# A change to a kernel

A Trainium2 kernel in raw Bass. Each change is traced through the code before it is run; then its result is given, and at the end why.

## The inputs

From the reference program:

~~~python
kernel_name = 'mk_vit_tower_d4_tok_img768_r4_6240df'
~~~

The reference program's inputs, by name, type and shape:

~~~text
x: float32 [16, 96, 96, 3]
L0_tok_W: float32 [768, 192]
L0_tok_class_emb: float32 [1, 1, 192]
L0_tok_pos_emb: float32 [1, 37, 192]
L0_attn_w_qkv: float32 [576, 192]
L0_attn_w_proj: float32 [192, 192]
L0_attn_b_proj: float32 [192]
L0_ffn_W_qkv: float32 [576, 192]
L0_ffn_b_qkv: float32 [576]
L0_ffn_W_gate: float32 [8, 192]
L0_ffn_b_gate: float32 [8]
L0_ffn_A: float32 [8, 16, 192]
L0_ffn_B_lora: float32 [8, 576, 16]
L0_ffn_W_proj: float32 [192, 192]
L0_ffn_b_proj: float32 [192]
L1_attn_Wq: float32 [192, 192]
L1_attn_Wk: float32 [192, 192]
L1_attn_bk: float32 [192]
L1_attn_Wv: float32 [192, 192]
L1_attn_bv: float32 [192]
L1_attn_gq: float32 [192]
L1_attn_gk: float32 [192]
L1_attn_Wo: float32 [192, 192]
L1_attn_bo: float32 [192]
L1_ffn_gumbel_weights: float32 [3]
L1_ffn_n1l_g: float32 [192]
L1_ffn_n1l_b: float32 [192]
L1_ffn_n1s_g: float32 [192]
L1_ffn_n1s_b: float32 [192]
L1_ffn_w_qkv: float32 [192, 576]
L1_ffn_w_proj: float32 [192, 192]
L1_ffn_b_proj: float32 [192]
L1_ffn_n2l_g: float32 [192]
L1_ffn_n2l_b: float32 [192]
L1_ffn_n2s_g: float32 [192]
L1_ffn_n2s_b: float32 [192]
L1_ffn_w_fc1: float32 [192, 768]
L1_ffn_b_fc1: float32 [768]
L1_ffn_w_fc2: float32 [768, 192]
L1_ffn_b_fc2: float32 [192]
L2_attn_w_qkv: float32 [192, 576]
L2_attn_w_proj: float32 [192, 192]
L2_attn_b_proj: float32 [192]
L2_ffn_weight_t: int8 [192, 192]
L2_ffn_bias: float32 [192]
L3_attn_w_qkv: float32 [192, 576]
L3_attn_b_qkv: float32 [576]
L3_attn_ln_gamma: float32 [192]
L3_attn_ln_beta: float32 [192]
L3_ffn_W1: float32 [8, 192, 768]
L3_ffn_b1: float32 [8, 768]
L3_ffn_W2: float32 [8, 768, 192]
L3_ffn_b2: float32 [8, 192]
L3_ffn_Wr: float32 [192, 8]
L3_ffn_br: float32 [8]
~~~

## The kernel

This version passes the check below. Parts that the changes do not touch are left out, as marked.

~~~python
import concourse.bass as bass
from concourse import mybir
from contextlib import ExitStack
B, TOK, D, H = 16, 37, 192, 12
HD = D // H
PAIRS = B // 2
GAP = 64
ROWS = GAP + TOK
T = B * TOK
HALF = D // 2
HH = H // 2
NG, HG = 4, 3
GR = HG * TOK
Q8 = 8
QT = Q8 * TOK
OB = -(-QT // GR)
BLOCKS = 2 * OB
LAST = QT - (OB - 1) * GR
PATCH_K = 6
HID, MT = 768, 6
NE, RANK, TOPK = 8, 16, 2
EPS = 1e-5
LORA_SCALE = 2.0
ACT_SCALE, EFF_SCALE = 0.02, 0.02 * 0.01
ROUND = 1.5 * 2.0 ** 23
SCALE = HD ** -0.5
SEGS = [("A_qkv", 3 * D), ("A_proj", D), ("B_qkv", 3 * D), ("B_gate", NE), ("B_down", 128), ("B_proj", D),
        ("C_qkv", 3 * D), ("C_proj", D), ("D_qkv", 3 * D), ("D_proj", D), ("D_fc1", HID),
        ("E_qkv", 3 * D), ("E_proj", D), ("G_qkv", 3 * D)]
SEG_DRAM, WCOLS = {}, 0
# ... lines 31 to 33 left out
LATE = SEG_DRAM["E_qkv"]
SEG_AT = {_n: (SEG_DRAM[_n] % LATE, _w) for _n, _w in SEGS}
WSETS = 8
WSET = HID + HID // 2 + MT * D
TOK_AT = max(LATE, WCOLS - LATE)
BUP_AT = TOK_AT + PATCH_K * D
FC2_AT = BUP_AT + 3 * D
KEYS_AT = FC2_AT + MT * D
REP_AT = KEYS_AT + 2 * HH * T
ARENA = REP_AT + 4 * Q8 * GR
W_AT = WCOLS - LATE
assert W_AT + WSETS * WSET <= ARENA
LOADS = [("A_qkv", "A_proj"), ("B_qkv", "B_proj"), ("C_qkv", "C_proj"), ("D_qkv", "D_fc1"), ("E_qkv", "G_qkv")]
CONSTS = [("ident", 128), ("mask_k", HH), ("mask_v", HG * HD), ("mask_kv", HH * (HD + 1)),
          ("tri", NE * NE), ("expand", 128), ("m96", 2 * D), ("m64", 2 * D), ("c96", 2), ("c64", 2)]
CONST_AT, CCOLS = {}, 0
for _n, _w in CONSTS:
    CONST_AT[_n] = (CCOLS, _w)
    CCOLS += _w
PARAMS = [("n1l_g", 2), ("n1l_b", 2), ("n1s_g", 2), ("n1s_b", 2), ("n2l_g", 2), ("n2l_b", 2), ("n2s_g", 2),
          ("n2s_b", 2), ("gq", 2), ("gk", 2), ("b_fc1", MT), ("b_fc2", 2), ("b1", NE * MT), ("gumbel", 3), ("h_gate", 3 * NE),
          ("bias_q", D), ("gamma", D), ("beta", D), ("pos", D), ("cls", D)]
PARAM_AT, PCOLS = {}, 0
for _n, _w in PARAMS:
    PARAM_AT[_n] = (PCOLS, _w)
    PCOLS += _w
LINEAR, SOFTMAX, COLUMN, POLY = "linear", "softmax", "column", "poly"
ATT = [("A", LINEAR), ("B", SOFTMAX), ("C", COLUMN), ("D", SOFTMAX), ("E", POLY), ("G", SOFTMAX)]
KIND = dict(ATT)
P8 = PAIRS // 2
VW = H * (HD + 1)
ZEROED = 11
PIECES = [(0, 0, 96), (0, 96, GR), (1, 0, 64), (1, 64, LAST)]
def block_rows(b):
    return LAST if b % OB == OB - 1 else GR
def blocks_of(c):
    first = OB * (c // 2) + 2 * (c % 2)
    return range(first, min(first + 2, OB * (c // 2 + 1)))
TILE = 128
SPARE = (TOPK * T - TOPK) // TILE
TILES = NE + SPARE
DEEP = -(-T // TILE)
COLS = NE * DEEP + 1
LOADED_BY = {"A": "A_qkv", "B": "B_qkv", "C": "C_qkv", "D": "D_qkv", "E": "E_qkv"}
MLP_BR = [(0,), (0, 1, 2)]
KEEP = [D, D // 2, D // 3]
IDLE_T = {("B", 1): 11, ("D", 1): 8, ("F", 1): 25, ("G", 1): 9, ("H", 0): 10, ("H", 1): 12}
IDLE_R = 19
IDLE_O = {("B", 0): 12, ("C", 0): 12, ("C", 1): 15, ("G", 1): 14}
IDLE_CUM, IDLE_SLOT, IDLE_ROWS = 9, 6, 12
PHASES = ([("tok", "P")]
          + [("A", p) for p in ("T", "F", "M", "O", "Z", "P")]
          + [("B", p) for p in ("T", "G", "H", "F", "S", "W", "X", "O", "Z", "P")]
          + [("C", p) for p in ("T", "K", "R", "S", "W", "X", "N", "O", "Z", "P")]
          + [("D", p) for p in ("T", "F", "S", "W", "X", "O", "Z", "P")] + [("D2", p) for p in ("T", "U", "V", "P")]
          + [("E", p) for p in ("T", "F", "S", "W", "X", "O", "Z", "P")]
          + [("F", p) for p in ("T", "P")]
          + [("G", p) for p in ("T", "F", "S", "W", "X", "O", "Z", "P")] + [("G2", "P")]
          + [("H", p) for p in ("T", "G", "C")])
ORDER = ("01000010101101101010110010000101010101010010100110110111001010011011010101011001001010100110110110101001010100110110010111")
SCHEDULE, _at = [], [0, 0]
for _q in map(int, ORDER):
    SCHEDULE.append(PHASES[_at[_q]] + (_q,))
    _at[_q] += 1
assert _at == [len(PHASES)] * 2
assert [_q for _n, _p, _q in SCHEDULE if (_n, _p) == ("H", "C")] == [0, 1]
NEXT_LN = {("tok", "P"): "A", ("A", "P"): "B", ("B", "P"): "C", ("C", "P"): "D", ("D", "P"): "D2", ("D2", "P"): "E",
           ("E", "P"): "F", ("F", "P"): "G", ("G", "P"): "G2", ("G2", "P"): "H"}
def phase_jobs(n, ph, q):
    cs, ps = range(2 * q, 2 * q + 2), range(P8 * q, P8 * q + P8)
    kind = KIND.get(n)
    if n == "tok":
        return [("tokT", c) for c in cs] + [("tok", c) for c in cs]
    if ph == "T":
        return [("nT", n, q, s) for s in range(2)]
    if (n, ph) == ("A", "F"):
        return [("q", n, q, s) for s in range(2)] + [("kv", p) for p in ps]
    if (n, ph) == ("A", "M"):
        return [("kvm", c, par) for c in cs for par in range(2)]
    if ph == "Z":
        return [("oT", n, q, s) for s in range(2)]
    if (n, ph) == ("H", "G"):
        return [("gate", n, q)]
    if (n, ph) == ("H", "C"):
        return [("cum", q), ("eT", q)] + [("eb", c) for c in cs] + [("table",), ("count",)] * q
    if ph == "G":
        return [("gate", q), ("a", q)]
# ... lines 121 to 134 left out
    if ph == "U":
        return [("f1", q, br, m) for br in MLP_BR[q] for m in range(MT)]
    if ph == "V":
        return [("f2", q, s) for s in (1, 0)]
# ... lines 139 to 146 left out
def job_order():
    return [j for step in SCHEDULE for j in phase_jobs(*step)]
class Signal:
    def __init__(self, sem, events):
        self.sem, self.index, self.seen = sem, {e: i for i, e in enumerate(events)}, 0
    def inc(self, event):
        assert self.index[event] == self.seen, (event, self.seen)
        self.seen += 1
        return self.sem, 1
    def at(self, event):
        return self.sem, self.index[event] + 1
def build_tower(nc, patches, wpack, c128, consts, params, w8, b2e, w1, w2, out):
    F, FB = mybir.dt.float32, mybir.dt.bfloat16
    ALU, ACT, AX = mybir.AluOpType, mybir.ActivationFunctionType, mybir.AxisListType
    ctx = ExitStack()
    with ctx:
        def sb(name, shape, dt=F):
            return ctx.enter_context(nc.sbuf_tensor(name, shape, dt))
        def sem(name):
            return ctx.enter_context(nc.semaphore(name))
# ... lines 167 to 224 left out
        I32 = mybir.dt.int32
        blank = sb("blank_rows", [TILE, D])
        before = sb("before", [128, 128])
        every = sb("every", [128, 128])
        valid = sb("valid", [128, OB * NE])
        token = sb("token", [128, BLOCKS, TOPK])
        begins = sb("begins", [128, COLS + 1])
        lane = sb("lane", [128, TILE])
        spare_row = sb("spare_row", [128, 1])
        base = sb("region_base", [1, OB * NE])
# ... lines 235 to 240 left out
        depth = sb("depth", [128, OB * TOPK])
        hit = ar[:].rearrange("p c x -> p (c x)")[:, 0:BLOCKS * TOPK * TILE].rearrange("p (x s) -> p x s", s=TILE)
        entry = vblk_raw[:, 0:BLOCKS * TOPK * 3 * COLS].rearrange("p (x w c) -> p x w c", w=3, c=COLS)
        unused = sb("unused", [128, COLS])
# ... lines 245 to 253 left out
        etf = et_raw[:].rearrange("p q g t -> p (q g t)")
        xT = [etf[:, 2 * TILE * b:2 * TILE * (b + 1)].rearrange("p (k t) -> p k t", k=2) for b in range(2)]
        hT = [etf[:, 4 * TILE + MT * TILE * b:4 * TILE + MT * TILE * (b + 1)].rearrange("p (m t) -> p m t", t=TILE) for b in range(2)]
        wset = [arena[:, W_AT + WSET * b:W_AT + WSET * (b + 1)] for b in range(WSETS)]
        w1b = [x[:, 0:HID] for x in wset]
        w1h = [x[:, HID:HID + HID // 2] for x in wset]
        w2b = [x[:, HID + HID // 2:].rearrange("p (m d) -> p m d", d=D) for x in wset]
        flat = T * D // 128
        spread = xy[:].rearrange("p a b c d -> p (a b c d)")
        low_y, high_y, h_flat = (spread[:, flat * x:flat * x + flat] for x in range(3))
        eT = [x2[q][0:NE].rearrange("p c d -> p (c d)")[:, 0:QT] for q in range(2)]
        PS = [ctx.enter_context(nc.psum_tensor(f"bank{b}", [128, 512], F)) for b in range(8)]
        def w(name, k, a=0, n=None):
            at, width = SEG_AT[name]
            n = width if n is None else n
            return wt[0:96 + k, at + k * width + a:at + k * width + a + n]
        def con(name, rows=128):
            at, width = CONST_AT[name]
            return cst[0:rows, at:at + width]
        def prm(name, rows=128):
            at, width = PARAM_AT[name]
            return par[0:rows, at:at + width]
# ... lines 276 to 284 left out
        def bank(j):
            return PS[where[j][0]]
        def filled(j):
            b, k = where[j]
            return bank_filled[b], k + 1
        def evacuated(j):
            b, k = where[j]
            return bank_read[b], k + 1
        def updated(name, c):
            job = {"tok": ("tok", c), "F": ("int", c), "D2": ("back", "D2", c), "G": ("back", "G", c)}.get(name, ("p", name, c))
            return g_done.at(c) if name == "G2" else evacuated(job)
        def freed(j):
            return bank_read[where[j][0]], 1
# ... lines 298 to 302 left out
        def steps(*which):
            return [(n, q) for n, ph, q in SCHEDULE if (n, ph) in which]
# ... lines 305 to 311 left out
        smax = [(n, p) for n, q in steps(*[(n, "S") for n in "BDG"]) for p in range(P8 * q, P8 * q + P8)]
# ... lines 313 to 320 left out
        mixed = sem("mixed")
        hid_mixed = sem("hid_mixed")
        gates = [(n, q) if n == "H" else q for n, q in steps(("B", "G"), ("H", "G"))]
        gate_exp = Signal(sem("gate_exp"), gates)
# ... lines 325 to 338 left out
        plan_ready, slots_ready, spares_ready = sem("plan_ready"), sem("slots_ready"), sem("spares_ready")
        w1_loaded = [sem(f"w1_loaded{b}") for b in range(WSETS)]
        w2_loaded = [sem(f"w2_loaded{b}") for b in range(WSETS)]
        x_loaded = [sem(f"x_loaded{j}") for j in range(TILES)]
        b1_ready = sem("b1_ready")
        xT_filled, xT_copied = sem("xT_filled"), sem("xT_copied")
        fc1_done, gelu_done = sem("fc1_done"), sem("gelu_done")
        fc2_done, y_ready, sent, stored = sem("fc2_done"), sem("y_ready"), sem("sent"), sem("stored")
        low_back, high_back = ([sem(f"{n}_back{x}") for x in range(2)] for n in ("low", "high"))
        h_stored, h_back, summed = sem("h_stored"), sem("h_back"), sem("summed")
        rows_x = nc.dram_tensor("rows_x", (TOPK * T + TILE, D), F).ap()
        rows_y = nc.dram_tensor("rows_y", (TOPK * T, D), F).ap()
        rows_h = nc.dram_tensor("rows_h", (T, D), F).ap()
        HALF = T * D // 256
        def even(x):
            return x.rearrange("t d -> (t d)").rearrange("(p x) -> p x", p=128)
        block = ctx.enter_context(nc.Block())
        def columns(b):
            return slice(QT * (b // OB) + GR * (b % OB), QT * (b // OB) + GR * (b % OB) + block_rows(b))
        def images(j, rows=96):
            return bank(j)[0:rows, 0:QT].rearrange("p (i k) -> p i k", k=TOK)
        def spaced(j, rows=96):
            return bank(j)[0:rows, :].rearrange("p (i k) -> p i k", k=GAP)[:, :, 0:TOK]
        def oct_rows(x, q, n):
            if n == 0:
                return x[QT * q:QT * q + (OB - 1) * GR].rearrange("(b p) d -> p b d", p=GR)
            return x[QT * q + (OB - 1) * GR:QT * q + QT]
        def oct_blocks(x, q, n):
            return x[:, OB * q:OB * q + OB - 1] if n == 0 else x[:, OB * q + OB - 1]
        def nt(k, n, q):
            if n == "A":
                return nT[k][:, Q8 * q:Q8 * q + Q8, 0:TOK]
            return nTc[k][:, QT * q:QT * q + QT].rearrange("p (i k) -> p i k", k=TOK)
        @block.sync
        def _(sp):
            sp.dma_start(tokw, c128[:, 0:PATCH_K * D].rearrange("p (k d) -> p k d", d=D)).then_inc(loaded["tokw"], 16)
            for c in range(PAIRS // 2):
                a = 2 * c % P8
                sp.dma_start(patch[2 * c // P8][:, a:a + 2], patches[:, 2 * c:2 * c + 2]).then_inc(loaded[f"patch{c}"], 16)
            sp.wait_ge(zeroed, ZEROED)
            for r in range(HG):
                at = PARAM_AT["pos"][0]
                sp.dma_start(posb[TOK * r:TOK * r + TOK], params[0:TOK, at:at + D]).then_inc(loaded["positions"], 16)
                at = PARAM_AT["cls"][0]
                sp.dma_start(clsb[TOK * r:TOK * r + 1], params[0:1, at:at + D]).then_inc(loaded["positions"], 16)
            sp.dma_start(par[:], params).then_inc(loaded["params"], 16)
            sp.dma_start(w8i[:], w8).then_inc(loaded["w8"], 16)
            sp.dma_start(b2t[:], b2e).then_inc(loaded["b2e"], 16)
            for first, last in LOADS:
                a, z = SEG_AT[first][0], SEG_AT[last][0] + 2 * SEG_AT[last][1]
                late = first == "E_qkv"
                if late:
                    for c in (1, 3):
                        sp.wait_ge(*updated("B", c))
                d = SEG_DRAM[first]
                sp.dma_start(wt[0:96, a:z], wpack[0:96, d:d + z - a]).then_inc(loaded[first], 16)
                sp.dma_start(wt[96:97, a:z], wpack[96:97, d:d + z - a]).then_inc(loaded[first], 16)
                if first == "A_qkv":
                    sp.dma_start(bup, c128[:, PATCH_K * D:PATCH_K * D + 3 * D]).then_inc(loaded["bup"], 16)
                if first == "C_qkv":
                    sp.dma_start(fc2w, c128[:, PATCH_K * D + 3 * D:].rearrange("p (m d) -> p m d", d=D)).then_inc(loaded["fc2w"], 16)
            sp.wait_ge(blank_ready, 1)
            sp.dma_start(rows_x[TOPK * T:], blank[:]).then_inc(blanked, 16)
            def load_w1(e, b):
                sp.dma_start(w1b[b], w1[e][:, 0]).then_inc(w1_loaded[b], 16)
                for i in range(2):
                    r = slice(64 * i, 64 * i + 64)
                    sp.dma_start(w1h[b][r].rearrange("p (x n) -> p x n", n=128),
                                 w1[e][r, 1].rearrange("p (x i n) -> p i x n", i=2, n=128)[:, i]).then_inc(w1_loaded[b], 16)
            def load_w2(e, b):
                sp.dma_start(w2b[b], w2[e]).then_inc(w2_loaded[b], 16)
            for c in (1, 3):
                sp.wait_ge(*updated("D2", c))
            for e in range(3):
                load_w1(e, e)
                load_w2(e, e)
            sp.wait_ge(*filled(("s", "G", P8 - 1)))
            for e in range(3, 5):
                load_w1(e, e)
                load_w2(e, e)
            sp.wait_ge(*filled(("s", "G", PAIRS - 1)))
            load_w1(5, 5)
            load_w2(5, 5)
            for p in (P8 - 1, PAIRS - 1):
                sp.wait_ge(*filled(("v", "G", p)))
            for e in range(6, 8):
                load_w1(e, e)
                load_w2(e, e)
            for q in octs:
                sp.wait_ge(*xn_ready.at(("H", q)))
                for k in range(TOPK):
                    for n, a, z in PIECES:
                        sp.dma_start(oct_rows(rows_x[T * k:T * k + T], q, n)[a:z], oct_blocks(xn, q, n)[a:z]).then_inc(x_stored, 16)
            sp.wait_ge(plan_ready, 2)
            for j in range(SPARE):
                e = sp.value_load(tile_of[0:1, 0, j:j + 1], min_val=0, max_val=NE - 1)
                b = j % WSETS
                sp.wait_ge(fc1_done, MT * (j + 1))
                load_w1(e, b)
                sp.wait_ge(fc2_done, j + 1)
                load_w2(e, b)
            for c in range(PAIRS // 2):
                sp.wait_ge(*evacuated(("eb", c)))
            for q in range(2):
                for n, a, z in PIECES:
                    sp.dma_start(oct_rows(rows_h, q, n)[a:z], oct_blocks(h, q, n)[a:z]).then_inc(h_stored, 16)
            sp.wait_ge(h_stored, 16 * 8)
            sp.dma_start(h_flat, even(rows_h)).then_inc(h_back, 16)
            sp.wait_ge(sent, 16 * TILES)
            sp.dma_start(low_y[:, 0:HALF], even(rows_y[0:T])[:, 0:HALF]).then_inc(low_back[0], 16)
            sp.dma_start(low_y[:, HALF:], even(rows_y[0:T])[:, HALF:]).then_inc(low_back[1], 16)
            sp.wait_ge(summed, 1)
            sp.dma_start(even(out)[:, 0:HALF], h_flat[:, 0:HALF]).then_inc(stored, 16)
            sp.wait_ge(stored, 32)
        @block.gpsimd
        def _(pool):
            g = nc.gpsimd
            links = [0]
            def link(ins):
                links[0] += 1
                ins.then_inc(pool_chain, 1)
                pool.wait_ge(pool_chain, links[0])
            link(g.memset(mhalf[:], -0.5))
            g.memset(blank[:], 0.0).then_inc(blank_ready, 1)
            link(g.memset(every[:], 1.0))
            link(g.affine_select(before[:], every[:], [[1, 128]], ALU.is_gt, 0.0, base=0, channel_multiplier=-1))
            link(g.iota(token[:], [[QT, 2], [GR, OB], [T, TOPK]], base=0, channel_multiplier=1, allow_small_or_imprecise_dtypes=True))
            link(g.memset(valid[:], 1.0))
            last = valid[:, (OB - 1) * NE:]
            link(g.affine_select(last, last, [[0, NE]], ALU.is_gt, 0.0, base=LAST, channel_multiplier=-1))
            link(g.iota(base[:], [[0, OB], [DEEP * TILE, NE]], base=1, channel_multiplier=0, allow_small_or_imprecise_dtypes=True))
            link(g.iota(begins[:], [[TILE, COLS + 1]], base=1, channel_multiplier=0, allow_small_or_imprecise_dtypes=True))
            link(g.iota(lane[:], [[1, TILE]], base=1 - TILE, channel_multiplier=0, allow_small_or_imprecise_dtypes=True))
            link(g.iota(spare_row[:], [[0, 1]], base=-TOPK * T, channel_multiplier=-1, allow_small_or_imprecise_dtypes=True))
            link(g.iota(marks[:, 0:4], [[TILE, 4]], base=TILE, channel_multiplier=0, allow_small_or_imprecise_dtypes=True))
            link(g.iota(marks[:, 4:], [[1, SPARE]], base=0, channel_multiplier=0, allow_small_or_imprecise_dtypes=True))
            pool.wait_ge(blank_ready, 1)
            g.memset(picked[:], 0.0).then_inc(route_consts, 1)
            def root(n, q):
                pool.wait_ge(*var_ready.at((n, q)))
                a = slice(OB * q, OB * q + OB)
                link(g.tensor_tensor(rstd[0:GR, a], rtmp[0:GR, a], mhalf[0:GR, a], ALU.pow))
                if n == "D":
                    link(g.tensor_tensor(rtmp[0:GR, a], mv[0:GR, a, 1], rstd[0:GR, a], ALU.mult))
                    link(g.tensor_tensor(rtmp[0:GR, a], rtmp[0:GR, a], rstd[0:GR, a], ALU.mult))
                    link(g.tensor_scalar(rtmp[0:GR, a], rtmp[0:GR, a], EPS, None, ALU.add))
                    link(g.tensor_tensor(rst2[0:GR, a], rtmp[0:GR, a], mhalf[0:GR, a], ALU.pow))
                g.tensor_tensor(nmr[0:GR, a], nmr[0:GR, a], rstd[0:GR, a], ALU.mult).then_inc(*rstd_ready.inc((n, q)))
                pool.wait_ge(*rstd_ready.at((n, q)))
            def root_qk(q):
                pool.wait_ge(*var_ready.at(("Cqk", q)))
                a = slice(2 * OB * q, 2 * OB * q + 2 * OB)
                link(g.tensor_scalar(rstd_qk[0:GR, a], mv_qk[0:GR, a, 1], EPS, None, ALU.add))
                g.tensor_tensor(rstd_qk[0:GR, a], rstd_qk[0:GR, a], mhalf[0:GR, a], ALU.pow).then_inc(*rstd_ready.inc(("Cqk", q)))
                pool.wait_ge(*rstd_ready.at(("Cqk", q)))
# ... lines 494 to 554 left out
            def rows_at(j):
                return slot_row[:, DEEP * j:DEEP * j + 1] if j < NE else tile_row[:, j - NE:j - NE + 1]
            def gather(j):
                g.indirect_dma_start(xt[j], None, rows_x, bass.IndirectOffsetOnAxis(rows_at(j), 0),
                                     bounds_check=TOPK * T + TILE - 1).then_inc(x_loaded[j], 16)
            pool.wait_ge(slots_ready, 1)
            pool.wait_ge(blanked, 16)
# ... lines 562 to 572 left out
            for j in range(TILES):
                pool.wait_ge(y_ready, j + 1)
                g.indirect_dma_start(rows_y, bass.IndirectOffsetOnAxis(rows_at(j), 0), yb[j], None,
                                     bounds_check=TOPK * T - 1, oob_is_err=False).then_inc(sent, 16)
        @block.scalar
        def _(act):
# ... lines 579 to 581 left out
            def mark(ins):
                links[0] += 1
                ins.then_inc(act_chain, 1)
# ... lines 585 to 616 left out
            def key_blocks(n, q):
                j = ("k", n, q, 0)
                act.wait_ge(*filled(j))
                mask = maskg[:, 0] if n == "C" else con("mask_k", 96)
                src = images(j)
                for x in range(HH):
                    ins = sc.activation(kblk[q][0][:, :, x], src, ACT.Copy, scale=mask[:, x:x + 1])
                    if x < HH - 1:
                        mark(ins)
                ins.then_inc(*freed(j))
# ... lines 627 to 629 left out
            for n, ph, q in SCHEDULE:
# ... lines 631 to 654 left out
                if ph == "G":
                    act.wait_ge(*evacuated(("gate", n, q) if n == "H" else ("gate", q)))
                    a = slice(OB * NE * q, OB * NE * q + OB * NE)
                    sc.activation(gsm[0:GR, 1, a], gsm[0:GR, 0, a], ACT.Exp).then_inc(*gate_exp.inc((n, q) if n == "H" else q))
                if ph == "H":
# ... lines 660 to 694 left out
                        act.wait_ge(*adrep_ready.at(("B", q)))
                    for p in ps:
                        j = ("t", n, p)
                        act.wait_ge(*filled(j))
                        sc.activation(et[q][:, :, 2 * TOK * (p % P8):2 * TOK * (p % P8) + 2 * TOK].rearrange("p g (i k) -> p g i k", k=TOK),
                                      bank(j)[0:GR, :].rearrange("p (g i k) -> p g i k", g=NG, k=GAP)[:, :, :, 0:TOK],
                                      ACT.Copy).then_inc(*freed(j))
                if ph == "O" and n == "C":
                    for c in range(2 * q, 2 * q + 2):
                        j = ("o", n, c)
                        act.wait_ge(*filled(j))
                        a = 2 * c - P8 * q
                        sc.activation(x2[q][0:ROWS, a:a + 2].rearrange("p c (h e) -> p (c h) e", e=HD),
                                      bank(j)[0:ROWS, 0:2 * VW].rearrange("p (c e) -> p c e", e=HD + 1)[:, :, 0:HD], ACT.Copy).then_inc(*freed(j))
                if (n, ph) == ("H", "C"):
                    j = ("eT", q)
                    act.wait_ge(*filled(j))
                    sc.activation(eT[q], bank(j)[0:NE, 0:QT], ACT.Copy).then_inc(*freed(j))
                if ph == "U":
                    for br in MLP_BR[q]:
                        for m in range(MT):
                            j = ("f1", q, br, m)
                            act.wait_ge(*filled(j))
                            sc.activation(hid[q][br][:, m], bank(j)[:, 0:QT], ACT.Gelu, bias=prm("b_fc1")[:, m:m + 1]).then_inc(*freed(j))
            for j in range(TILES):
                b = j % 2
                if j < NE:
                    bias = prm("b1")[:, MT * j:MT * j + MT]
                else:
                    if j == NE:
                        act.wait_ge(plan_ready, 2)
                    e = act.value_load(tile_of[0:1, 0, j - NE:j - NE + 1], min_val=0, max_val=NE - 1)
                    bias = b1cur[:, b]
                    sc.activation(bias, par[:, bass.ds(e * MT + PARAM_AT["b1"][0], MT)], ACT.Copy).then_inc(b1_ready, 1)
                    act.wait_ge(b1_ready, j - NE + 1)
                act.wait_ge(fc1_done, MT * (j + 1))
                for m in range(MT):
                    sc.activation(hT[b][:, m], PS[2 * b + m % 2][:, TILE * (m // 2):TILE * (m // 2) + TILE], ACT.Gelu,
                                  bias=bias[:, m:m + 1]).then_inc(gelu_done, 1)
            act.wait_ge(sent, 16 * TILES)
            act.dma_start(high_y[:, 0:HALF], even(rows_y[T:2 * T])[:, 0:HALF]).then_inc(high_back[0], 16)
            act.dma_start(high_y[:, HALF:], even(rows_y[T:2 * T])[:, HALF:]).then_inc(high_back[1], 16)
            act.wait_ge(summed, 2)
            act.dma_start(even(out)[:, HALF:], h_flat[:, HALF:]).then_inc(stored, 16)
        @block.vector
        def _(dve):
            v = nc.vector
            links = [0]
            def mark(ins):
                links[0] += 1
                ins.then_inc(dve_chain, 1)
            def settle():
                dve.wait_ge(dve_chain, links[0])
            def link(ins):
                mark(ins)
                settle()
            def pair_stats(upd, c):
                n, q = NEXT_LN[upd, "P"], c // 2
                dve.wait_ge(*updated(upd, c))
                for b in blocks_of(c):
                    m = block_rows(b)
                    mark(v.bn_stats(stats[0:m, b], yt[q][0:m, b % OB] if n in ("D2", "G2") else h[0:m, b]))
            def moments(n, q):
                settle()
                for b in range(OB * q, OB * q + OB):
                    m = block_rows(b)
                    mark(v.bn_aggr(mv[0:m, b], stats[0:m, b]))
                settle()
                a = slice(OB * q, OB * q + OB)
                mark(v.tensor_scalar(nmr[0:GR, a], mv[0:GR, a, 0], -1.0, None, ALU.mult))
                v.tensor_scalar(rtmp[0:GR, a], mv[0:GR, a, 1], EPS, None, ALU.add).then_inc(*var_ready.inc((n, q)))
            def nt_copy(n, q):
                j = ("nT", n, q, 1)
                dve.wait_ge(*filled(j))
                src = images(j)
# ... lines 770 to 782 left out
            def key_blocks(n, q):
                j = ("k", n, q, 1)
                dve.wait_ge(*filled(j))
                mask = maskg[:, 1] if n == "C" else con("mask_k", 96)
                src = images(j)
                v.tensor_tensor(kblk[q][1], src.unsqueeze(2).broadcast_to([96, Q8, HH, TOK]),
                                mask.unsqueeze(1).unsqueeze(3).broadcast_to([96, Q8, HH, TOK]), ALU.mult).then_inc(*freed(j))
            def value_blocks(n, p):
                j = ("v", n, p)
                dve.wait_ge(*filled(j))
                src = bank(j)[0:GR, 0:2 * D].rearrange("p (a r e) -> p a r e", r=HG, e=HD)
                m = con("mask_v", GR).rearrange("p (r e) -> p r e", e=HD).unsqueeze(1).broadcast_to([GR, 2 * NG, HG, HD])
                v.tensor_tensor(vblk[:, 2 * p:2 * p + 2].rearrange("p i g r e -> p (i g) r e")[:, :, :, 0:HD], src, m, ALU.mult).then_inc(*freed(j))
            def score_pair(n, p):
                j = ("s", n, p)
                dve.wait_ge(*filled(j))
                sc = bank(j)[0:ROWS, 0:H * TOK].rearrange("p (h k) -> p h k", k=TOK)
                link(v.tensor_reduce(mx[0:ROWS, p], sc, AX.X, ALU.max))
                v.tensor_tensor(ar[0:ROWS, p].rearrange("p (h k) -> p h k", k=TOK), sc,
                                mx[0:ROWS, p].unsqueeze(2).broadcast_to([ROWS, H, TOK]), ALU.subtract).then_inc(*freed(j))
            def column_softmax(p):
                j = ("t", "C", p)
                dve.wait_ge(*filled(j))
                sc = bank(j)[0:GR, :].rearrange("p (a k) -> p a k", k=GAP)[:, :, 0:TOK]
                link(v.tensor_reduce(mx[0:GR, p, 0:2 * NG], sc, AX.X, ALU.max))
                v.tensor_tensor(ar[0:GR, p, 0:2 * NG * TOK].rearrange("p (a k) -> p a k", k=TOK), sc,
                                mx[0:GR, p, 0:2 * NG].unsqueeze(2).broadcast_to([GR, 2 * NG, TOK]), ALU.subtract).then_inc(*freed(j))
            def column_norm(p):
                dve.wait_ge(*col_exp.at(p))
                e = ar[0:GR, p, 0:2 * NG * TOK]
                tot, inv = rs[0:GR, p, 0:2 * NG], rs[0:GR, p, H:H + 2 * NG]
                link(v.tensor_reduce(tot, e.rearrange("p (a k) -> p a k", k=TOK), AX.X, ALU.add))
                link(v.reciprocal(inv, tot))
                a = 2 * TOK * (p % P8)
                v.tensor_tensor(et[p // P8][:, :, a:a + 2 * TOK].rearrange("p g (i k) -> p g i k", k=TOK),
                                e.rearrange("p (g i k) -> p g i k", g=NG, k=TOK),
                                inv.rearrange("p (g i) -> p g i", g=NG).unsqueeze(3).broadcast_to([GR, NG, 2, TOK]),
                                ALU.mult).then_inc(*et_ready.inc(p))
            def poly(p):
                j, q = ("t", "E", p), p // P8
                dve.wait_ge(*filled(j))
                a = 2 * TOK * (p % P8)
                v.tensor_scalar(et[q][:, :, a:a + 2 * TOK].rearrange("p g (i k) -> p g i k", k=TOK),
                                bank(j)[0:GR, :].rearrange("p (g i k) -> p g i k", g=NG, k=GAP)[:, :, :, 0:TOK],
                                1.0, 0.0, ALU.add, ALU.max).then_inc(*freed(j))
            def add_bank(j, c, dst, other):
                m, n = block_rows(blocks_of(c)[-1]), len(blocks_of(c))
                dve.wait_ge(*filled(j))
                v.tensor_tensor(dst, bank(j)[0:m, 0:n * D].rearrange("p (c d) -> p c d", d=D), other, ALU.add).then_inc(*freed(j))
            def part(x, c, q=0):
                b = blocks_of(c)
                return x[0:block_rows(b[-1]), b[0] - OB * q:b[-1] - OB * q + 1]
# ... lines 835 to 857 left out
            def route_gate(q):
                j, a, m = ("gate", "H", q), slice(OB * q, OB * q + OB), OB * NE
                dve.wait_ge(*filled(j))
                lg = bank(j)[0:GR, 0:m].rearrange("p (c e) -> p c e", e=NE)
# ... lines 862 to 884 left out
            def route_spots(q):
                j, a, m, n = ("cum", q), slice(OB * q, OB * q + OB), OB * NE, TOPK * OB
                at, last, part = (taken[0:GR, x].rearrange("p (c e) -> p c e", e=NE) for x in range(3))
                low, high = (spot[0:GR, a, x] for x in range(TOPK))
# ... lines 889 to 908 left out
                link(v.tensor_reduce(depth[0:GR], past_begin[0:GR], AX.X, ALU.add))
                link(v.scalar_tensor_tensor(depth[0:GR], depth[0:GR], -float(TILE), spots, ALU.mult, ALU.add))
                v.tensor_tensor(hit[0:GR, n * q:n * q + n], depth[0:GR].unsqueeze(2).broadcast_to([GR, n, TILE]),
                                lane[0:GR].unsqueeze(1).broadcast_to([GR, n, TILE]), ALU.is_equal).then_inc(*hits_ready.inc(q))
                dve.wait_ge(*hits_ready.at(q))
            def slot_tables():
                j = ("table",)
                dve.wait_ge(*filled(j))
                row, gate, busy = (bank(j)[:, COLS * x:COLS * x + COLS] for x in range(3))
                link(v.tensor_scalar(unused[:], busy, 1.0, spare_row[:], ALU.subtract, ALU.mult))
                v.tensor_tensor(slot_row[:], row, unused[:], ALU.add).then_inc(slots_ready, 1)
                v.tensor_copy(slot_gate[:], gate).then_inc(*freed(j))
                dve.wait_ge(*evacuated(j))
            def plan_tiles():
                at = [0]
                def room(n):
                    at[0] += n
                    return plan[:, at[0] - n:at[0]]
# ... lines 927 to 960 left out
            for n, ph, q in SCHEDULE:
# ... lines 962 to 1066 left out
                if ph == "S":
                    if kind == SOFTMAX:
                        for p in ps:
                            score_pair(n, p)
                if (n, ph) == ("C", "X"):
                    for p in ps:
                        column_softmax(p)
                if ph == "N":
                    for p in ps:
                        column_norm(p)
                if (n, ph) == ("E", "X"):
                    for p in ps:
                        poly(p)
                if ph == "W":
                    for p in ps:
                        value_blocks(n, p)
                if (n, ph) == ("F", "T"):
                    qf = [big[0:96, q, a * QT:(a + 1) * QT] for a in range(4)]
                    for s in range(2):
                        j = ("nT", "F", q, s)
                        dve.wait_ge(*filled(j))
                        v.tensor_scalar(qf[2 * s], bank(j)[0:96, 0:QT], 1.0 / ACT_SCALE, 127.0, ALU.mult, ALU.min).then_inc(*freed(j))
                    for s in range(2):
                        dve.wait_ge(*evacuated(("nT", "F", q, s)))
                        mark(v.tensor_scalar(qf[2 * s + 1], qf[2 * s], -128.0, ROUND, ALU.max, ALU.add))
                    settle()
                    for s in range(2):
                        v.tensor_scalar(nq[:, s, QT * q:QT * q + QT], qf[2 * s + 1],
                                        ROUND, None, ALU.subtract).then_inc(*nq_ready.inc((q, s)))
                if ph == "U" and q == 1:
                    for br in MLP_BR[q]:
                        g, now, sofar = prm("gumbel")[:, br:br + 1], hid[q][br], hid[q][br - 1]
                        for m in range(0, MT, 2):
                            t = slice(m, m + 2)
                            for x in range(2):
                                dve.wait_ge(*evacuated(("f1", q, br, m + x)))
                            if br:
                                dve.wait_ge(hid_mixed, (br - 1) * MT // 2 + m // 2 + 1)
                                v.scalar_tensor_tensor(now[:, t], now[:, t], g, sofar[:, t], ALU.mult, ALU.add).then_inc(hid_mixed, 1)
                            else:
                                v.tensor_scalar(now[:, t], now[:, t], g, None, ALU.mult).then_inc(hid_mixed, 1)
                if ph == "V":
                    if q == 1:
                        dve.wait_ge(mixed, 1)
                    for s in (1, 0):
                        j = ("f2", q, s)
                        dve.wait_ge(*filled(j))
                        bias = prm("b_fc2", 96)[:, s:s + 1] if q == 0 else b2s[:, s:s + 1]
                        v.tensor_scalar(oT[s][0:96, QT * q:QT * q + QT], bank(j)[0:96, 0:QT],
                                        bias, None, ALU.add).then_inc(*freed(j))
                if ph == "P" and n not in ("tok", "G2"):
                    if (n, ph) in (("C", "P"), ("D2", "P"), ("F", "P")):
                        dve.wait_ge(*h_plus.at(("D" if n == "D2" else n, q)))
                    for c in cs:
                        j = phase_jobs(n, ph, q)[c - 2 * q]
                        hc2, xn2, y2 = part(h, c), part(xn, c), part(yt[q], c, q)
                        if n == "F":
                            dve.wait_ge(*filled(j))
                            v.scalar_tensor_tensor(hc2, bank(j)[0:hc2.shape[0], 0:hc2.shape[1] * D].rearrange("p (c d) -> p c d", d=D), EFF_SCALE, hc2,
                                                   ALU.mult, ALU.add).then_inc(*freed(j))
                        elif n in "DG":
                            add_bank(j, c, y2, xn2)
                        else:
                            add_bank(j, c, hc2, hc2)
                        pair_stats(n, c)
                if n == "G2":
                    dve.wait_ge(*xn_ready.at((n, q)))
                    dve.wait_ge(*h_plus.at(("G", q)))
                    for c in cs:
                        a, hc = part(x2[q], c, q), part(h, c)
                        link(v.tensor_tensor(a, a, prm("gamma", a.shape[0]).unsqueeze(1).broadcast_to(list(a.shape)), ALU.mult))
                        v.tensor_tensor(hc, hc, a, ALU.add).then_inc(*g_done.inc(c))
                        pair_stats(n, c)
                if (n, ph) in NEXT_LN:
                    moments(NEXT_LN[n, ph], q)
# ... lines 1142 to 1145 left out
            def copy_x(j):
                dve.wait_ge(xT_filled, j + 1)
                if j >= 2:
                    dve.wait_ge(fc1_done, MT * (j - 1))
                v.tensor_copy(xT[j % 2][:, 0], PS[6 + j % 2][:, 0:TILE]).then_inc(xT_copied, 1)
                for i in range(2):
                    v.tensor_copy(xT[j % 2][64 * i:64 * i + 64, 1], PS[6 + j % 2][0:64, TILE:2 * TILE]).then_inc(xT_copied, 1)
            def weigh_y(j):
                dve.wait_ge(fc2_done, j + 1)
                if j == NE:
                    dve.wait_ge(spares_ready, 2 * SPARE)
                gate = slot_gate[:, DEEP * j:DEEP * j + 1] if j < NE else tile_gate[:, j - NE:j - NE + 1]
                v.tensor_scalar(yb[j], PS[4 + j % 2][:, 0:D], gate, None, ALU.mult).then_inc(y_ready, 1)
            copy_x(0)
            for j in range(TILES):
# ... lines 1161 to 1165 left out
            dve.wait_ge(h_back, 16)
            for x, half in ((0, slice(0, HALF)), (1, slice(HALF, flat))):
                dve.wait_ge(low_back[x], 16)
                link(v.tensor_tensor(h_flat[:, half], h_flat[:, half], low_y[:, half], ALU.add))
# ... lines 1170 to 1172 left out
        def _(pe):
            mm = nc.tensor.matmul
            done = [0]
            def start_job(j):
                assert order[done[0]] == j, (order[done[0]], j)
                done[0] += 1
                b, k = where[j]
                if k:
                    pe.wait_ge(bank_read[b], k)
                return PS[b]
            def end_job(j, last):
                last.then_inc(bank_filled[where[j][0]], 1)
            def wait_evacuated(*jobs):
                for j in jobs:
                    pe.wait_ge(*evacuated(j))
            def keep_busy(j, n):
                b, k = where[j]
                if k:
                    pe.wait_ge(bank_read[b], k)
                for _ in range(n):
                    mm(PS[b][:, 0:128], ident, ident, start=True, stop=True)
            def transposes(j, src, s):
                ps = start_job(j)
                for p in range(P8):
                    last = nc.tensor.transpose(ps[0:96, 128 * p:128 * p + ROWS], src[0:ROWS, p, 96 * s:96 * s + 96], ident[0:ROWS, 0:ROWS])
                end_job(j, last)
            def block_transposes(j, src, s, split=96):
                ps, rows = start_job(j), split if s == 0 else D - split
                for b in range(OB):
                    m = block_rows(b)
                    last = nc.tensor.transpose(ps[0:rows, GR * b:GR * b + m], src[0:m, b, split * s:split * s + rows], ident[0:m, 0:m])
                end_job(j, last)
            def blocks_back(j, c):
                ps = start_job(j)
                for i, b in enumerate(blocks_of(c)):
                    for s in range(2):
                        last = nc.tensor.transpose(ps[0:block_rows(b), D * i + 96 * s:D * i + 96 * s + 96], oT[s][0:96, columns(b)], ident[0:96, 0:96])
                end_job(j, last)
            def pair_cols(t, k, p):
                return t[k][0:96 + k].rearrange("p i k -> p (i k)")[:, 128 * p:128 * p + ROWS]
            def feature_job(j, seg, col, q, s, lora=False):
                ps = start_job(j)
                o = ps[0:96, 0:QT]
                for k in range(2):
                    last = mm(o, w(seg, k, col + 96 * s, 96), nt(k, j[1], q)[0:96 + k], start=(k == 0), stop=(k == 1 and not lora))
                if lora:
                    last = mm(o, bup[:, col + 96 * s:col + 96 * s + 96], ad[q], start=False, stop=True)
                end_job(j, last)
            def token_job(j, t, p, wk, n):
                ps = start_job(j)
                for k in range(2):
                    last = mm(ps[0:ROWS, 0:n], pair_cols(t, k, p), wk(k), start=(k == 0), stop=(k == 1))
                end_job(j, last)
            def value_job(n, p):
                j = ("v", n, p)
                q = p // P8
                ps = start_job(j)
                for i in range(2):
                    o = ps[0:GR, D * i:D * i + D]
                    im = 2 * (p % P8) + i
                    for k in range(2):
                        last = mm(o, nrep[q][k][0:96 + k, im], w(n + "_qkv", k, 2 * D, D), start=(k == 0), stop=(k == 1 and n != "B"))
                    if n == "B":
                        last = mm(o, adrep[q][:, im], bup[:, 2 * D:3 * D], start=False, stop=True)
                end_job(j, last)
            def turn_x(j):
                pe.wait_ge(x_loaded[j], 16)
                if j >= 2:
                    pe.wait_ge(xT_copied, 3 * (j - 1))
                nc.tensor.transpose(PS[6 + j % 2][:, 0:TILE], xt[j][:, 0:128], ident)
                nc.tensor.transpose(PS[6 + j % 2][0:64, TILE:2 * TILE], xt[j][:, 128:D], ident).then_inc(xT_filled, 1)
            def fc1(j):
                pe.wait_ge(xT_copied, 3 * (j + 1))
                pe.wait_ge(w1_loaded[j % WSETS], 48 * (j // WSETS) + 48)
                if j >= 2:
                    pe.wait_ge(gelu_done, MT * (j - 1))
                def hidden(m):
                    return PS[2 * (j % 2) + m % 2][:, TILE * (m // 2):TILE * (m // 2) + TILE]
                for m in range(MT):
                    mm(hidden(m), w1b[j % WSETS][:, 128 * m:128 * m + 128], xT[j % 2][:, 0], start=(m < 2), stop=False)
                for m in range(MT):
                    r = slice(64 * (m % 2), 64 * (m % 2) + 64)
                    mm(hidden(m), w1h[j % WSETS][r, 128 * (m // 2):128 * (m // 2) + 128], xT[j % 2][r, 1],
                       start=False, stop=(m >= MT - 2)).then_inc(fc1_done, 1)
            def fc2(j):
                pe.wait_ge(gelu_done, MT * (j + 1))
                pe.wait_ge(w2_loaded[j % WSETS], 16 * (j // WSETS) + 16)
                if j >= 2:
                    pe.wait_ge(y_ready, j - 1)
                for m in range(MT):
                    last = mm(PS[4 + j % 2][:, 0:D], hT[j % 2][:, m], w2b[j % WSETS][:, m], start=(m == 0), stop=(m == MT - 1))
                last.then_inc(fc2_done, 1)
            pe.wait_ge(loaded["tokw"], 16)
            for n, ph, q in SCHEDULE:
                kind = KIND.get(n)
                cs, ps8 = range(2 * q, 2 * q + 2), range(P8 * q, P8 * q + P8)
                if n == "tok":
                    for c in cs:
                        pe.wait_ge(loaded[f"patch{c}"], 16)
                        ps = start_job(("tokT", c))
                        for s in range(2):
                            for k in range(PATCH_K):
                                x = big[:, q, ROWS * k:ROWS * k + P8 * PATCH_K * ROWS].rearrange("p (c x) -> p c x", c=P8)
                                x = x[:, 2 * c - P8 * q:2 * c - P8 * q + 2, 0:2 * GAP].rearrange("p c (i t) -> p c i t", i=2)[:, :, :, 0:TOK]
                                last = mm(ps[0:96, 256 * s:256 * s + QT // 2], tokw[:, k, 96 * s:96 * s + 96], x, start=(k == 0), stop=(k == PATCH_K - 1))
                        end_job(("tokT", c), last)
                    if q == 0:
                        pe.wait_ge(loaded["consts"], 16)
                    wait_evacuated(*[("tokT", c) for c in cs])
                    for c in cs:
                        blocks_back(("tok", c), c)
                if ph == "T":
                    if (n, q) in IDLE_T:
                        keep_busy(("nT", n, q, 0), IDLE_T[n, q])
                    pe.wait_ge(*xn_ready.at((n, q)))
                    for s in range(2):
                        block_transposes(("nT", n, q, s), x2[q] if n in ("D", "D2") else xn[:, OB * q:OB * q + OB], s, 128 if n == "H" else 96)
                    if n in LOADED_BY and q == 0:
                        pe.wait_ge(loaded[LOADED_BY[n]], 32)
                if (n, ph) == ("A", "F"):
                    wait_evacuated(("nT", n, q, 0), ("nT", n, q, 1))
# ... lines 1294 to 1297 left out
                if ph == "M":
                    for c in cs:
                        wait_evacuated(("kv", 2 * c), ("kv", 2 * c + 1))
                        for pr in range(2):
                            ps = start_job(("kvm", c, pr))
                            r = slice(GAP * pr, GAP * pr + TOK)
                            for i in range(2):
                                for s in range(2):
# ... lines 1306 to 1327 left out
                if (n, ph) == ("H", "G"):
                    ps = start_job(("gate", n, q))
                    hg = prm("h_gate").rearrange("p (k e) -> p k e", k=3)
                    mm(ps[0:GR, 0:OB * NE], ones[:, 0:GR], hg[0:1, 2].unsqueeze(1).broadcast_to([1, OB, NE]), start=True, stop=False)
                    wait_evacuated(("nT", n, q, 0), ("nT", n, q, 1))
                    for k, rows in ((0, 128), (1, D - 128)):
                        for b in reversed(range(OB)):
                            last = mm(ps[0:block_rows(b), NE * b:NE * b + NE], nTc[k][0:rows, columns(OB * q + b)],
                                      hg[0:rows, k], start=False, stop=(k == 1 and b == 0))
                    end_job(("gate", n, q), last)
                elif (n, ph) == ("H", "C"):
# ... lines 1339 to 1342 left out
                    w8_ = OB * NE
                    mm(ps[0:GR, 0:w8_], before[0:GR, 0:GR], picked[0:GR, OB * q:OB * q + OB].rearrange("p c e -> p (c e)"), start=True, stop=False)
                    for r in range(OB * (q + 1) - 1):
                        to = max(r + 1 - OB * q, 0)
                        mm(ps[0:GR, NE * to:w8_], every[0:GR, 0:GR], picked[0:GR, r:r + 1].broadcast_to([GR, OB - to, NE]), start=False, stop=False)
                    end_job(("cum", q), mm(ps[0:GR, 0:w8_], ones[:, 0:GR], base[:], start=False, stop=True))
                    pe.wait_ge(*disp_ready.at(("H", q)))
                    ps = start_job(("eT", q))
# ... lines 1351 to 1467 left out
                if ph == "U":
                    wait_evacuated(("nT", n, q, 0), ("nT", n, q, 1))
                    for br in MLP_BR[q]:
                        parts = [(k, min(96, KEEP[br] - 96 * k)) for k in range(2) if KEEP[br] > 96 * k]
                        for m in range(MT):
                            j = ("f1", q, br, m)
                            ps = start_job(j)
                            for x, (k, r) in enumerate(parts):
# ... lines 1476 to 1478 left out
                if ph == "V":
                    pe.wait_ge(loaded["fc2w"], 16)
                    for s in (1, 0):
                        ps = start_job(("f2", q, s))
                        groups = [(64, 96, 1), (0, 64, 2)] if (q, s) == (1, 0) else [(96 * s, 96 * s + 96, 0)]
                        for a, z, br in groups:
                            for m in range(MT):
                                if q == 0:
                                    wait_evacuated(("f1", q, br, m))
                                elif m % 2 == 0:
                                    pe.wait_ge(hid_mixed, (br * MT + m) // 2 + 1)
                                last = mm(ps[a - 96 * s:z - 96 * s, 0:QT], fc2w[:, m, a:z], hid[q][br][:, m], start=(m == 0), stop=(m == MT - 1))
                        end_job(("f2", q, s), last)
                if (n, ph) == ("F", "P"):
# ... lines 1493 to 1517 left out
            for _ in range(IDLE_ROWS):
                mm(PS[6][:, 0:128], ident, ident, start=True, stop=True)
            turn_x(0)
            for j in range(TILES):
# ... lines 1522 to 1527 left out
def kernel(**inputs):
# ... lines 1529 to 1534 left out
    def ktiles(wm, bias=None):
        n = wm.shape[1]
        o = np.zeros((97, 2, n), f32)
        o[0:96] = wm.reshape(2, 96, n).transpose(1, 0, 2)
        if bias is not None:
            o[96, 1] = bias
        return o.reshape(97, 2 * n)
# ... lines 1542 to 1554 left out
    P = 16
# ... lines 1556 to 1564 left out
    def cput(o, table, name, val):
        at, width = table[name]
        val = np.asarray(val, f32)
        o[0:val.shape[0], at:at + width] = val.reshape(val.shape[0], width)
# ... lines 1569 to 1604 left out
    arrays = {
        "patches": patches, "wpack": wpack, "c128": c128, "consts": consts, "params": params,
        "w8": np.ascontiguousarray(a["L2_ffn_weight_t"].reshape(2, 96, D).transpose(1, 0, 2)).reshape(96, 2 * D).view(np.int32), "b2e": a["L3_ffn_b2"],
        "w1": np.stack([a["L3_ffn_W1"][:, 0:128], np.concatenate([a["L3_ffn_W1"][:, 128:]] * 2, 1)], 2),
        "w2": a["L3_ffn_W2"].reshape(NE, MT, 128, D).transpose(0, 2, 1, 3),
    }
    arrays = {f"in_{k}": np.ascontiguousarray(v) for k, v in arrays.items()}
    nc = _bacc.Bacc("TRN2", target_bir_lowering=False, num_devices=1)
    args = [nc.dram_tensor(k, v.shape, _mybir.dt.from_np(v.dtype), kind="ExternalInput").ap() for k, v in arrays.items()]
    args.append(nc.dram_tensor("out_0", (T, D), _mybir.dt.float32, kind="ExternalOutput").ap())
# ... lines 1615 to 1618 left out
~~~

## The check

Each version is built for the chip and then run in the instruction-level simulator with its race detector on. The run must end, and the outputs must be finite and agree with the reference within bounds. A version can fail by a data race, a semaphore race, a deadlock, NaN or inf, wrong values, a read of memory that it has not written, or a refusal by the build. The simulator fills memory that was never written with NaN and refuses most reads of bytes that still belong to an earlier tile. The race detector takes semaphore waits and drains, with what follows from them, as order. Queue order serves between TensorE's matmuls and transposes, except in the row-tile case below; on another engine it does not order a compute instruction's write after an earlier compute instruction's read, whatever the distance. It also counts as data races, when nothing orders them, two engines on one PSUM bank and 32-partition quadrant, reads included; two matmuls from different row tiles of one tiling mode into one bank and quadrant; and two Pool instructions in which different Q7 cores both read or both write the same 16 partitions, the cores being counted from each operand's start partition. A wait on an engine's compute instruction covers its earlier compute instructions. Most reads of SBUF or PSUM bytes last written under another tensor's name are refused, padding included.

## Change 1, to the kernel above

~~~diff
--- before.py
+++ after.py
@@ -80,6 +80,7 @@
 IDLE_T = {("B", 1): 11, ("D", 1): 8, ("F", 1): 25, ("G", 1): 9, ("H", 0): 10, ("H", 1): 12}
 IDLE_R = 19
 IDLE_O = {("B", 0): 12, ("C", 0): 12, ("C", 1): 15, ("G", 1): 14}
+LAG = 4
 IDLE_CUM, IDLE_SLOT, IDLE_ROWS = 9, 6, 12
 PHASES = ([("tok", "P")]
           + [("A", p) for p in ("T", "F", "M", "O", "Z", "P")]
@@ -403,8 +404,7 @@
                 sp.dma_start(w1b[b], w1[e][:, 0]).then_inc(w1_loaded[b], 16)
                 for i in range(2):
                     r = slice(64 * i, 64 * i + 64)
-                    sp.dma_start(w1h[b][r].rearrange("p (x n) -> p x n", n=128),
-                                 w1[e][r, 1].rearrange("p (x i n) -> p i x n", i=2, n=128)[:, i]).then_inc(w1_loaded[b], 16)
+                    sp.dma_start(w1h[b][r], w1[e][r, 1, HID // 2 * i:HID // 2 * (i + 1)]).then_inc(w1_loaded[b], 16)
             def load_w2(e, b):
                 sp.dma_start(w2b[b], w2[e]).then_inc(w2_loaded[b], 16)
             for c in (1, 3):
@@ -433,9 +433,9 @@
             for j in range(SPARE):
                 e = sp.value_load(tile_of[0:1, 0, j:j + 1], min_val=0, max_val=NE - 1)
                 b = j % WSETS
-                sp.wait_ge(fc1_done, MT * (j + 1))
+                sp.wait_ge(fc1_done, MT * (j + LAG))
+                sp.wait_ge(fc2_done, j + 1)
                 load_w1(e, b)
-                sp.wait_ge(fc2_done, j + 1)
                 load_w2(e, b)
             for c in range(PAIRS // 2):
                 sp.wait_ge(*evacuated(("eb", c)))
@@ -1250,10 +1250,11 @@
                     return PS[2 * (j % 2) + m % 2][:, TILE * (m // 2):TILE * (m // 2) + TILE]
                 for m in range(MT):
                     mm(hidden(m), w1b[j % WSETS][:, 128 * m:128 * m + 128], xT[j % 2][:, 0], start=(m < 2), stop=False)
-                for m in range(MT):
-                    r = slice(64 * (m % 2), 64 * (m % 2) + 64)
-                    mm(hidden(m), w1h[j % WSETS][r, 128 * (m // 2):128 * (m // 2) + 128], xT[j % 2][r, 1],
-                       start=False, stop=(m >= MT - 2)).then_inc(fc1_done, 1)
+                for x in range(MT // 2):
+                    for i in range(2):
+                        r = slice(64 * i, 64 * i + 64)
+                        mm(hidden(x + MT // 2 * i), w1h[j % WSETS][r, 128 * x:128 * x + 128], xT[j % 2][r, 1],
+                           start=False, stop=(x == MT // 2 - 1)).then_inc(fc1_done, 1)
             def fc2(j):
                 pe.wait_ge(gelu_done, MT * (j + 1))
                 pe.wait_ge(w2_loaded[j % WSETS], 16 * (j // WSETS) + 16)
~~~

### Trace

**Step 1. Hunks.**
- Constant `LAG = 4` is added. It is used once, on the sync queue.
- `load_w1`: the half-K part `w1h[b][r]` is filled from `w1[e][r, 1, HID // 2 * i:HID // 2 * (i + 1)]` instead of the interleaved view. It touches SBUF `wset[b]` columns 768 to 1151 and semaphore `w1_loaded[b]`.
- The spare loop on sync: the first wait becomes `fc1_done >= MT * (j + LAG)`, and the `fc2_done` wait moves above `load_w1`.
- `fc1`: the second loop now runs over `x`, `i`. It writes `hidden(x + MT // 2 * i)` from rows `64 * i`, and touches PSUM banks 0 to 3 and `fc1_done`.

**Step 2. Shape and content of the new DMA.**
`w1` is a stack on axis 2 of two [NE, 128, 768] arrays, so `w1[e]` is [128, 2, 768]. The source with `r` of 64 rows, index 1 and 384 columns is [64, 384]. The destination `w1h[b][r]` is [64, HID // 2] = [64, 384], so they match.

The second array is `W1[:, 128:]` twice along the rows, so rows 0-63 and rows 64-127 both hold input features 128 to 191. After the change, rows 0-63 hold hidden columns 0-383 (m = 0, 1, 2) and rows 64-127 hold hidden columns 384-767 (m = 3, 4, 5). Every byte of `w1h[b]` is written. Three DMAs of 16 still give 48, which is what `48 * (j // WSETS) + 48` expects.

**Step 3. Does the matmul read the matching weights?**
With `i`, `x` the stationary operand is rows 64i.., columns 128x.., which is hidden chunk 3i + x by step 2. The target is `hidden(x + 3 * i)`, the same chunk. The moving operand `xT[j % 2][r, 1]` is rows 64i of the copied second half, and `copy_x` writes both halves from `PS[6 + j % 2][0:64, ...]`, so both carry features 128-191. Arithmetically each chunk gets its right product. Six increments of `fc1_done` per tile remain (3 × 2).

**Step 4. Can the sync waits stall?**
SPARE = (2·592 − 2) // 128 = 1182 // 128 = 9, and TILES = 17.
- j = 0: waits for fc1_done >= 24 (tiles 0 to 3) and fc2_done >= 1, then loads set 0 for tile 8. Tile 8's `fc1` needs w1_loaded[0] >= 96. Tiles 0 to 3 do not need this load.
- j = 4: fc1_done >= 48 means tiles 0 to 7, and the load feeds tile 12.
- j = 5: fc1_done >= 54 means tile 8, fed by the load of j = 0.
- j = 8: b = 0, waits for fc1_done >= 72 (tiles up to 11) and fc2_done >= 9. It serves tile 16. Tile 11 was fed by j = 3.

Each wait names tiles j + 3 and j, whose own loads were issued at j − 5 or earlier. No cycle appears on the printed lines. The PE's final loop body is left out, but a `fc2` lag of a tile or two behind `fc1` fits these counts.

**Step 5. Does the load overwrite weights that are still read?**
Set j % 8 is last read by tile j. `fc1_done >= 6(j + 4)` covers all of fc1(j), and `fc2_done >= j + 1` covers fc2(j). Both waits are now ahead of both loads, which is stricter than before. The waits close this one.

**Step 6. Accumulation flags.**
For j = 0 the first loop gives start on m = 0 (bank 0) and m = 1 (bank 1). Those clear the bank's bits, while m = 2 to 5 find bits clear and overwrite. The second loop has start False everywhere and adds. The stop flag falls on x = 2, i.e. m = 2 (bank 0) and m = 5 (bank 1). Those are the last write to each bank. The Trainium skill's PSUM page says `last_mm` has no observable effect on the bits. Values are unaffected.

**Step 7. Which bank does each row tile write?**
`hidden(m)` is `PS[2 * (j % 2) + m % 2]` at columns 128·(m // 2). A K of 64 starting at partition 0 or 64 puts the matmul on row tile 0 or row tile 64 of the 64-row mode. For j = 0 the old loop ran:
- m even: rows 0-63, bank 0.
- m odd: rows 64-127, bank 1.

So each row tile owned one bank. The new loop issues:
- x=0, i=0: m=0, rows 0-63, bank 0, columns 0-127.
- x=0, i=1: m=3, rows 64-127, bank 1, columns 128-255.
- x=1, i=0: m=1, rows 0-63, bank 1, columns 0-127.
- x=1, i=1: m=4, rows 64-127, bank 0, columns 256-383.
- x=2, i=0: m=2, rows 0-63, bank 0, columns 128-255.
- x=2, i=1: m=5, rows 64-127, bank 1, columns 256-383.

Because MT // 2 = 3 is odd, adding 3·i flips the parity of m, and bank parity no longer follows the row half. Bank 1 is written by row tile 64 (m=3) and next by row tile 0 (m=1). Bank 0 is written by row tile 0 (m=0), then row tile 64 (m=4), then row tile 0 (m=2).

**Step 8. Does anything order those pairs?**
Between the six matmuls there is only `.then_inc(fc1_done, 1)`. No `pe.wait_ge` stands inside the loop, so queue order is all there is. The check states that queue order does not serve across row tiles, and that two matmuls from different row tiles of one tiling mode into one bank and quadrant count as a race. The outputs span 128 partitions, so all four quadrants coincide. Disjoint columns do not help: the Trainium skill's PSUM page states that different row tiles cannot access one bank at the same time, and reports collisions for such pairs per bank × quadrant.

**Step 9. Would the pair escape through the tiling mode?**
The first loop's matmuls use `w1b[...]` with all 128 rows, a different mode from the 64-row one. But m=3 and m=1 are both K = 64, M = 128, so they share one mode. The exemption does not apply. For j = 1 the same happens in banks 2 and 3, and j = 16 repeats it in banks 0 and 1.

**Step 10. Other places.**
The scalar engine reads `PS[2 * b + m % 2]` after `fc1_done >= 6(j + 1)`, which needs all six increments, and the PE reuses those banks after `gelu_done`. Semaphore counts keep their totals. No new name lacks a writer.

**Step 11. Weighing.**
The data layout, DMA counts and sync waits all hold. The bank assignment does not: it is certain on every schedule, first met in fc1(0) at m=3 followed by m=1 in bank 1. A build refusal has no supporting line, and values would probably be right if the matmuls completed in order. The forecast is a data race between row tiles on a PSUM bank.

Verdict before the run: it fails with a data race (chance of passing: 4 in 100).

### Result

The version failed with a data race.

~~~text
PsumBankConflict: PSUM bank conflict (core 0): PE WRITE(bank1) and the earlier PE WRITE(bank1) both use PSUM bank 1, partitions 0-31, and nothing orders them: the earlier instruction is PE instruction #1733 and engine PE is only synchronized with PE instructions through #1723. PSUM collision: two Tensor Engine matmuls from different row tiles (stationary operands at SBUF partitions 64 and 0, tiling mode 64x128) write the same PSUM bank quadrant (partitions 0-127 and 0-127) without ordering. The PE array runs different row tiles of one tiling mode concurrently; on trn2 this is NRT error 1004 (PSUM_COLLISION) at 4 or more fp32 columns per matmul and silently wrong sums at 1-2 columns.
Prior Instruction I-5583 :  PE Matmult out=[dt.float32@bank1_set+128:[[512, 128], [1, 128]]] in=[dt.float32@et_set+151680:[[2368, 64], [1, 128]], dt.float32@arena_set+1378688:[[21488, 64], [1, 128]]] start_tensor_calc=False stop_tensor_calc=False tile_size=(64, 128) tile_position=(64, 0)  update:S[fc1_done]++1
Current Instruction I-5584 :  PE Matmult out=[dt.float32@bank1_set:[[512, 128], [1, 128]]] in=[dt.float32@et_set+128:[[2368, 64], [1, 128]], dt.float32@arena_set+3584:[[21488, 64], [1, 128]]] start_tensor_calc=False stop_tensor_calc=False tile_size=(64, 128) tile_position=(0, 0)  update:S[fc1_done]++1
~~~

## Trying a fix

Step 7 found this fault in `fc1`: I-5583 is m=3 (bank 1 at +128, tile position 64) and I-5584 is m=1 (bank 1 at +0, position 0). The repair picks the bank by `m // (MT // 2)`, in writer and reader alike, and starts each bank once.

~~~diff
--- before.py
+++ after.py
@@ -730,5 +730,5 @@
                 act.wait_ge(fc1_done, MT * (j + 1))
                 for m in range(MT):
-                    sc.activation(hT[b][:, m], PS[2 * b + m % 2][:, TILE * (m // 2):TILE * (m // 2) + TILE], ACT.Gelu,
+                    sc.activation(hT[b][:, m], PS[2 * b + m // (MT // 2)][:, TILE * (m % (MT // 2)):TILE * (m % (MT // 2)) + TILE], ACT.Gelu,
                                   bias=bias[:, m:m + 1]).then_inc(gelu_done, 1)
             act.wait_ge(sent, 16 * TILES)
@@ -1248,7 +1248,7 @@
                     pe.wait_ge(gelu_done, MT * (j - 1))
                 def hidden(m):
-                    return PS[2 * (j % 2) + m % 2][:, TILE * (m // 2):TILE * (m // 2) + TILE]
+                    return PS[2 * (j % 2) + m // (MT // 2)][:, TILE * (m % (MT // 2)):TILE * (m % (MT // 2)) + TILE]
                 for m in range(MT):
-                    mm(hidden(m), w1b[j % WSETS][:, 128 * m:128 * m + 128], xT[j % 2][:, 0], start=(m < 2), stop=False)
+                    mm(hidden(m), w1b[j % WSETS][:, 128 * m:128 * m + 128], xT[j % 2][:, 0], start=(m % (MT // 2) == 0), stop=False)
                 for x in range(MT // 2):
                     for i in range(2):
~~~

Chunks 0 to 2 come from row tile 0 and stay in the even bank; chunks 3 to 5 come from row tile 64 and stay in the odd one. The starts at m=0 and m=3 clear each bank once, and the activation reads the same places. Columns 0 to 383 and all counts remain. The risk is a left-out user of the old placement, or a stall from `LAG` that the race hid; both look unlikely. Chance of passing: 92 in 100.

The patched version passed the check.

The run confirms that the banks no longer race and that the build, waits and values hold in the simulator; the patched version was not run on a chip. The patch cures the fault by placement and adds no wait. It keeps `LAG`, the contiguous `w1h` load and the alternating row halves, and gives up nothing of the change. The forecast's doubt about a left-out user of the old placement did not show. The start flags were not tested alone.

## Why change 1 failed

The rule that decides the case is in the check and in the Trainium skill's PSUM page: different row tiles of one mode may not write one bank and quadrant unordered, and TensorE queue order does not cover that. Before the change, `r = slice(64 * (m % 2), ...)` tied the row tile to the bank parity.

A chip would be harmed: the page measures error 1004 at 4 or more fp32 columns, and here there are 128.

The trace in hindsight. The cause was reached. Steps 7 and 8 decided it: the listed order and the missing wait predict the exact pair of the message. Step 9 rightly excludes the mode exemption. Step 7 finds the right pairs, but its reason, that `MT // 2` is odd, is false. Within one row half `x` steps the chunk by one, so `m % 2` sends each row tile to both banks whatever the parity of `MT // 2`; an even `MT // 2` would have put both row halves of each `x` into the same bank. Step 4 rested partly on the left-out PE loop body, and said so. The patched version keeps the `LAG` waits and the new `w1h` layout and passes, which settles the stall, overwrite and layout doubts of steps 2 to 5 for the simulator.

To carry over. When row-tiled matmuls are reordered or their output chunks renumbered, list for each one its stationary start partition, its PSUM bank and its output quadrants, and check that no bank and quadrant receives two row tiles of one mode with nothing but queue order between them. A bank choice by chunk parity is safe here only while the row half follows the same parity.
